# A change to a kernel

A Trainium2 kernel in raw Bass. Each change is traced through the code before it is run; then its result is given, and at the end why.

## The inputs

From the reference program:

~~~python
kernel_name = 'mk_xattn_seq_d2_seqx_r4_6e86c1'
~~~

The reference program's inputs, by name, type and shape:

~~~text
x: float32 [8, 256, 256]
ctx_1024: float32 [8, 256, 256]
mask_Bx1xSxS2_bk0: bool [8, 1, 256, 256]
mask_Bx1xSxS2_bf1: bool [8, 1, 256, 256]
mask_BxSxS2_ik1: int32 [8, 256, 256]
L0_xattn_sWq: float32 [256, 256]
L0_xattn_sbq: float32 [256]
L0_xattn_sWk: float32 [256, 256]
L0_xattn_sbk: float32 [256]
L0_xattn_sWv: float32 [256, 256]
L0_xattn_sbv: float32 [256]
L0_xattn_sWo: float32 [256, 256]
L0_xattn_sbo: float32 [256]
L0_xattn_cWq: float32 [256, 256]
L0_xattn_cbq: float32 [256]
L0_xattn_cWk: float32 [256, 256]
L0_xattn_cbk: float32 [256]
L0_xattn_cWv: float32 [256, 256]
L0_xattn_cbv: float32 [256]
L0_xattn_cWo: float32 [256, 256]
L0_xattn_cbo: float32 [256]
L0_xattn_W1: float32 [256, 1024]
L0_xattn_b1: float32 [1024]
L0_xattn_W2: float32 [1024, 256]
L0_xattn_b2: float32 [256]
L1_xattn_W_Q: float32 [256, 256]
L1_xattn_W_K: float32 [256, 256]
L1_xattn_W_V: float32 [256, 256]
L1_xattn_W_O: float32 [256, 256]
L1_xattn_gamma: float32 [256]
L1_xattn_beta: float32 [256]
~~~

## The kernel

This version passes the check below. Parts that the changes do not touch are left out, as marked.

~~~python
from contextlib import ExitStack
import numpy as np
import concourse.bass as bass
from concourse import mybir
P = 128
BATCH, TOKENS, WIDTH, HEADS, HIDDEN = 8, 256, 256, 16, 1024
HEAD = WIDTH // HEADS
STAGES = 3
UNITS = STAGES * BATCH
HALVES = WIDTH // P
PAIRS = HEADS // 2
PARTS = 3
HALF_ROWS = PARTS * HEAD
STACK_ROWS = 2 * HALF_ROWS
MAX_ROWS = STACK_ROWS + 4
BLOCKS = 2
BLOCK_PAIRS = PAIRS // BLOCKS
BLOCK_SLOTS = HEADS // BLOCKS
STACK_COPIES = 16 * 2 * PARTS
GROUPS = 4
LAG = 14
FIRST_T = HEADS - LAG
# ... lines 23 to 34 stand in the diff
BLOCKED = -2.0 ** 100
ALL_BLOCKED = TOKENS * BLOCKED
HUGE = 3.0e38
EPS = 1e-5
NEWTON = 3
NEWTON_OPS = 4 * NEWTON
F32 = mybir.dt.float32
F32R = mybir.dt.float32r
BF16 = mybir.dt.bfloat16
# ... lines 44 to 48 left out
class Unit:
    def __init__(self, n, n_min, p):
        self.n, self.p = n, p
        self.u = n * 2 + p
        self.u_min = 2 * n_min + p
        self.stage = self.u_min // BATCH
        self.valid = 0 <= self.u_min < UNITS
        self.batch = self.u - BATCH * self.stage
def reached(eng, sem, unit, per, count, back=0):
    least = per * (unit.u_min - back) + count
    if unit.u_min - back >= 0 and least > 0:
        eng.wait_ge(sem, unit.u * per + (count - per * back))
def landed(eng, sem, unit, per, back=0, count=None):
    if unit.u_min - 2 * back >= 0:
# ... lines 63 to 68 stand in the diff
STAGED = (2, 1, -2)
def steps():
    def work(i):
        out = []
        for par in range(2):
            for ahead in AHEAD:
                u = 2 * i + par + ahead
                has_stage = ahead in STAGED and 0 <= u < UNITS
                out.append((u // BATCH if has_stage else 0 <= u < UNITS, u >= 2))
        return out
    runs = []
    for i in range(-1, UNITS // 2 + 1):
# ... lines 81 to 85 left out
def run_steps(eng, body, before=None):
    for run, (first, end) in enumerate(steps()):
        if before and run in before:
# ... lines 89 to 108 left out
def build(nc, t):
    ctx = ExitStack()
    with ctx:
        def sb(name, shape, dt=F32):
            return ctx.enter_context(nc.sbuf_tensor(name, shape, dt))
        def sem(name):
            return ctx.enter_context(nc.semaphore(name))
        def sem2(name):
            return [sem(f"{name}{p}") for p in range(2)]
# ... lines 118 to 120 left out
        wo = [sb(f"wo{s}", [P, HALVES, WIDTH]) for s in range(STAGES)]
# ... lines 122 to 125 left out
        zero_col = sb("zero_col", [P, HALVES])
        b1 = sb("b1", [P, HIDDEN // P])
        b2 = sb("b2", [P, HALVES])
        gamma = sb("gamma", [P, WIDTH])
        beta = sb("beta", [P, WIDTH])
        ident = sb("ident", [P, P])
# ... lines 132 to 143 left out
        bias = two("bias", [P, HALVES, TOKENS], BF16)
# ... lines 145 to 159 left out
        sums = sb("sums", [P, GROUPS, TOKENS])
        rcp = sb("rcp", [P, HALVES, HEADS])
        res = two("res", [P, HALVES, TOKENS])
        hid = sb("hid", [P, HIDDEN // P, TOKENS])
        ctx_tok = hid[:, 0:HALVES]
        ctx_feat = hid[:, HALVES:2 * HALVES]
        stats = sb("stats", [P, HALVES, 6])
        aggr = sb("aggr", [P, HALVES, 2])
        var_eps = sb("var_eps", [P, HALVES])
        guess_bits = sb("guess_bits", [P, HALVES], I32)
        rstd = sb("rstd", [P, 2, HALVES])
        newton = sb("newton", [P, 3, HALVES])
        def bank(name):
            return ctx.enter_context(nc.psum_tensor(name, [P, 512], F32))
        ps_a = bank("ps_a")
        ps_s = [bank(f"ps_s{i}") for i in range(2)]
        ps_t = [bank(f"ps_t{i}") for i in range(2)]
        ps_o = bank("ps_o")
        ps_d = [bank(f"ps_d{i}") for i in range(2)]
        x_wait = nc.dram_tensor("x_wait", [UNITS, WIDTH, TOKENS], F32).ap()
        first_in = {c: sem(f"first_in_{c}") for c in "qkv"}
        cols_in, ident_in, signs_in, wo_in, sign_in, sign_set = (
            sem("cols_in"), sem("ident_in"), sem("signs_in"), sem("wo_in"), sem("sign_in"), sem("sign_set"))
        only_in, table_set = sem("only_in"), sem("table_set")
        late_in, last_in, ffn_in = sem("late_in"), sem("last_in"), sem("ffn_in")
        w_hi, w_lo_first, w_lo_late, x_hi, x_lo = sem("w_hi"), sem("w_lo_first"), sem("w_lo_late"), sem("x_hi"), sem("x_lo")
        const_set, ident_set, k_cols_set = sem("const_set"), sem("ident_set"), sem("k_cols_set")
        in_ready, mask_ready = sem2("in_ready"), sem2("mask_ready")
        stack_ready = [sem2(f"stack_ready_{j}_") for j in range(BLOCKS)]
        m_ready = [sem2(f"m_ready_{j}_") for j in range(BLOCKS)]
        res_ready, stored = sem2("res_ready"), sem2("stored")
        count_mm, q_mm, k_mm, v_mm = sem("count_mm"), sem("q_mm"), sem("k_mm"), sem("v_mm")
        m_turned, s_mm, t_mm, pv_mm = sem("m_turned"), sem("s_mm"), sem("t_mm"), sem("pv_mm")
        sums_turned, ctx_turned, o_mm = sem("sums_turned"), sem("ctx_turned"), sem("o_mm")
        hid_mm, ffn_mm = sem("hid_mm"), sem("ffn_mm")
        bias_set, bias_a_set, some_set, handed = sem("bias_set"), sem("bias_a_set"), sem("some_set"), sem("handed")
        q_out, k_out, v_out = sem("q_out"), sem("k_out"), sem("v_out")
        q_hi, k_hi, q_lo, k_lo, k_first_set = sem("q_hi"), sem("k_hi"), sem("q_lo"), sem("k_lo"), sem("k_first_set")
# ... lines 198 to 205 stand in the diff
        LATE = 3 + 2 + 2 + 2
        def col(stage, which):
            if stage == 2:
                return zero_col
            return cols[:, stage, "qkvo".index(which)]
        def landing(s, c):
            if s == 0:
                return probs[:, 0, "qkv".index(c)].rearrange("p (t e) -> p t e", t=HALVES)
            if s == 1:
                i = "qkv".index(c)
                return w1[:].rearrange("p t (n e) -> p (t n) e", e=WIDTH)[:, HALVES * i:HALVES * (i + 1)]
            return wo[0][:] if c == "k" else w_land[:]
# ... lines 218 to 221 left out
        def _(sp):
            def load(e):
                reached(sp, x_lo, e, 2, 2, back=1)
                apart(sp, sp_passed)
                x_in = t["x"][e.batch] if e.stage == 0 else x_wait[e.u]
# ... lines 227 to 229 left out
                if e.stage == 0:
                    for t_ in range(HALVES):
                        sp.dma_start(xq[:, t_], x_in[t_ * P:(t_ + 1) * P]).then_inc(in_ready[e.p], 16)
                else:
                    sp.dma_start(xq[:], feat(x_in)).then_inc(in_ready[e.p], 16)
                    sp.dma_start(xkv[:], feat(t["ctx"][e.batch])).then_inc(in_ready[e.p], 16)
# ... lines 236 to 243 left out
            def copy_stacks(a, j):
                reached(sp, t_mm, a, HEADS, BLOCK_SLOTS * (j + 1), back=2)
                apart(sp, sp_passed)
                for parts, stack, part, places, done in ((q_parts, q_stack, 0, (0, 1), q_hi), (q_parts, q_stack, 1, (2,), q_lo),
                                                         (k_parts, k_second, 0, (0, 2), k_hi), (k_parts, k_second, 1, (1,), k_lo)):
                    reached(sp, done, a, 1, 1)
                    apart(sp, sp_passed)
                    for c in places:
                        sp.dma_start(stack[j][a.p][2 * HEAD * c:2 * HEAD * (c + 1)].bitcast(F32),
                                     parts[:, part, j, :].bitcast(F32)).then_inc(stack_ready[j][a.p], 16)
            def copy_max(c, j):
                reached(sp, m_out, c, BLOCKS, j + 1)
                apart(sp, sp_passed)
                reached(sp, t_mm, c, HEADS, BLOCK_SLOTS * (j + 1), back=2)
                apart(sp, sp_passed)
                sp.dma_start(q_stack[j][c.p][STACK_ROWS:MAX_ROWS].bitcast(F32),
                             m_rows[:].bitcast(F32)).then_inc(m_ready[j][c.p], 16)
            def load_res(d):
                landed(sp, stored, d, 16, back=1)
                apart(sp, sp_passed)
# ... lines 264 to 272 stand in the diff
                    reached(sp, d_done, d, 1, 1)
                    apart(sp, sp_passed)
                    sp.dma_start(feat(x_wait[d.u + BATCH]), res[d.p][:]
                                 ).then_inc(stored[d.p], 16)
# ... lines 277 to 284 stand in the diff
                if a.valid:
                    copy_stacks(a, 0)
                if b.valid:
                    copy_max(b, 0)
                if a.valid:
                    copy_stacks(a, 1)
                if d.valid:
                    store(d)
            load(Unit(0, 0, 0))
            load_mask(Unit(0, 0, 0))
            sp.dma_start(cols[:], t["cols"]).then_inc(cols_in, 16)
# ... lines 296 to 301 stand in the diff
            def count_blocked(a, d):
                reached(pe, bias_a_set, a, 1, 1)
                reached(pe, k_out, a, HALVES, HALVES, back=1)
                if d.valid:
                    reached(pe, sums_out, d, BLOCKS, BLOCKS)
                for k in range(HALVES):
                    last = mm(ps_o[:, TOKENS:2 * TOKENS], ones[:], bias_a[:, k, :], start=(k == 0), stop=(k == HALVES - 1))
                last.then_inc(count_mm, 1)
            passes = [(k, left, right) for left, right in ((0, 0), (0, 1), (1, 0)) for k in range(HALVES)]
            def project(to, stationary, moving, done, m):
                for i, (k, left, right) in enumerate(passes):
                    last = mm(to[:, m * TOKENS:(m + 1) * TOKENS], stationary[:, left, k, m * P:(m + 1) * P],
                              moving[:, right, k, :], start=(i == 0), stop=(i == len(passes) - 1))
                if m == HALVES - 1:
                    last.then_inc(done, 1)
            def weights_ready(a, c):
                if a.u_min % BATCH == 0:
                    pe.wait_ge(w_lo_late if a.stage else w_lo_first, 3 * max(a.stage - 1, 0) + "qkv".index(c) + 1)
# ... lines 320 to 338 left out
            def scores(b, slot):
# ... lines 340 to 347 left out
                for q in range(HALVES):
                    last = mm(ps_s[slot % 2][:, q * TOKENS:(q + 1) * TOKENS],
# ... lines 350 to 352 left out
                last.then_inc(s_mm, 1)
            def turn_max(c, j, a):
                reached(pe, max_lo, c, BLOCKS, j + 1)
                to = ps_o if j else ps_a
# ... lines 357 to 367 left out
                for q in range(HALVES):
                    last = nc.tensor.transpose(to[0:4 * BLOCK_PAIRS, q * P:(q + 1) * P],
                                               mx_parts[:, q].bitcast(F32).rearrange("p h c r -> p (h c r)"), ident[:])
                last.then_inc(m_turned, 1)
            def scores_less_max(c, slot):
                j = block_of(slot)
                if slot == 0:
                    if c.u_min == 0:
# ... lines 376 to 378 left out
                if slot % BLOCK_SLOTS == 0:
                    landed(pe, m_ready[j], c, 16)
                reached(pe, exp_done, c, HEADS, slot - 1)
                if slot < 1:
                    reached(pe, exp_done, c, HEADS, HEADS + slot - 1, back=1)
                if not second(slot):
                    mm(ps_t[slot % 2][:], ident16[:], bias_c[c.p][:].rearrange("p t q -> p (t q)"), start=True, stop=False,
                       skip_group_check=True)
                k_stack = (k_second if second(slot) else k_first)[j][c.p]
                for k in range(HALVES):
                    last = mm(ps_t[slot % 2][:, k * TOKENS:(k + 1) * TOKENS],
                              k_stack[0:MAX_ROWS, pair_of(slot), k * P:(k + 1) * P],
# ... lines 391 to 412 stand in the diff
                    reached(pe, d_done, d, 1, 1, back=1)
                for g in range(GROUPS):
                    last = nc.tensor.transpose(ps_d[q][:, g * P:(g + 1) * P], sums[:, g, q * P:(q + 1) * P], ident[:])
                last.then_inc(sums_turned, 1)
            def turn_ctx(d):
                reached(pe, normed, d, 2, 2)
                for f in range(HALVES):
                    for q in range(HALVES):
                        last = nc.tensor.transpose(ps_d[0][:, f * TOKENS + q * P:f * TOKENS + (q + 1) * P],
                                                   ctx_tok[:, q, f * P:(f + 1) * P], ident[:])
                last.then_inc(ctx_turned, 1)
            def project_out(d, m):
                if m == 0:
                    reached(pe, ctx_out, d, HALVES, HALVES)
                w_out = wo[d.stage]
                if d.stage < 2:
                    for k in range(HALVES):
                        last = mm(ps_d[1][:, m * TOKENS:(m + 1) * TOKENS], w_out[:, k, m * P:(m + 1) * P],
                                  ctx_feat[:, k, :], start=(k == 0), stop=(k == HALVES - 1))
                else:
# ... lines 433 to 437 left out
                    for k in range(HALVES):
                        last = mm(ps_d[1][:, m * WIDTH + k * P:m * WIDTH + (k + 1) * P],
                                  res[d.p][:, k, m * P:(m + 1) * P], ident[:], start=False,
                                  stop=(k == HALVES - 1), skip_group_check=True)
                if m == HALVES - 1:
                    last.then_inc(o_mm, 1)
            def hidden(d, m2):
                if m2 == 0 and d.u_min == BATCH:
                    pe.wait_ge(ffn_in, 32)
                if m2 == 0:
                    pe.wait_ge(y_set, (d.batch + 1) * 2)
                elif m2 > 1:
                    pe.wait_ge(relu_done, d.batch * 8 + 2 * (m2 - 1))
                for m in range(2):
                    for k in range(HALVES):
                        o = (2 * m2 + m) * P
                        last = mm(ps_d[m2 % 2][:, m * TOKENS:(m + 1) * TOKENS], w1[:, k, o:o + P],
                                  res[d.p][:, k, :], start=(k == 0), stop=(k == HALVES - 1))
                last.then_inc(hid_mm, 1)
            def ffn_out(d, piece):
                m, part = divmod(piece, 2)
                if piece == 0:
                    pe.wait_ge(relu_done, (d.batch + 1) * 8)
                for k in range(4 * part, 4 * part + 4):
                    last = mm(ps_d[m][:, 0:TOKENS], w2[:, k, m * P:(m + 1) * P],
# ... lines 463 to 470 stand in the diff
                        count_blocked(a, d)
                    for j, of in ((0, b), (1, c)):
                        if of.valid and k == AT["pe_turn_max"][j]:
                            turn_max(of, j, a)
                    for q in range(HALVES):
                        if d.valid and k == AT["pe_turn_sums"][q]:
                            turn_sums(d, q)
                    for m in range(HALVES):
                        if a.valid and k == AT["pe_q"][m]:
                            project_q(a, m)
                    for m in range(HALVES):
                        if a.valid and k == AT["pe_k"][m]:
                            project_k(a, m)
                    for m in range(HALVES):
                        if a.valid and k == AT["pe_v"][m]:
                            project_v(a, m)
                    if b.valid:
                        scores(b, k)
                    if k < LAG and c.valid:
                        scores_less_max(c, k + FIRST_T)
                    if k >= LAG and b.valid:
                        scores_less_max(b, k - LAG)
# ... lines 493 to 498 stand in the diff
                    if d.valid and d.stage == 1:
                        for m2 in range(4):
                            if k == AT["pe_hidden"][m2]:
                                hidden(d, m2)
                        for piece in range(4):
                            if k == AT["pe_ffn_out"][piece]:
                                ffn_out(d, piece)
            def all_of_late():
# ... lines 507 to 510 left out
        def _(dve):
            nc.vector.memset(zero_col[:], 0.0).then_inc(const_set, 1)
# ... lines 513 to 515 left out
            for p in range(2):
                nc.vector.memset(v_c[p][:, :, :, HEAD:32], 1.0).then_inc(const_set, 1)
# ... lines 518 to 523 left out
            def take_q(a):
# ... lines 525 to 528 left out
                for m in range(HALVES):
                    nc.vector.scalar_tensor_tensor(out=qf[:, m], in0=ps_a[:, m * TOKENS:(m + 1) * TOKENS],
                                                   scalar=col(a.stage, "q")[:, m:m + 1], in1=some[:],
                                                   op0=ALU.add, op1=ALU.mult).then_inc(q_out, 1)
            def row_max(b, slot):
# ... lines 534 to 539 left out
                if second(slot):
                    nc.vector.tensor_reduce(mx[b.p][:, :, place[0], place[1], place[2]],
                                            ps_s[slot % 2][:].rearrange("p (t q) -> p t q", t=HALVES),
                                            AXIS.X, ALU.max).then_inc(max_set, 2)
                    return
                for q in range(HALVES):
                    at = ps_s[slot % 2][:, q * TOKENS:(q + 1) * TOKENS]
                    nc.vector.tensor_tensor_reduce(at, at, bias[b.p][:, q], 1.0, -HUGE, ALU.add, ALU.max,
                                                   mx[b.p][:, q, place[0], place[1], place[2]:place[2] + 1]
                                                   ).then_inc(max_set, 1)
            def set_max_lo(c, j):
                reached(dve, max_hi, c, BLOCKS, j + 1)
                nc.vector.tensor_tensor(mx_parts[:, :, :, 1], mx[c.p][:, :, j], mx_parts[:, :, :, 0].bitcast(F32),
                                        ALU.subtract).then_inc(max_lo, 1)
            def normalise(d, q):
# ... lines 555 to 561 left out
                to = ctx_tok[:, q].rearrange("p (s r) -> p s r", r=HEAD)
                nc.vector.tensor_tensor(to, of, rcp[:, q, :, None].broadcast_to([P, HEADS, HEAD]),
                                        ALU.mult).then_inc(normed, 1)
            def residual(d):
                reached(dve, o_mm, d, 1, 1)
                landed(dve, res_ready, d, 16)
                for m in range(HALVES):
                    out = nc.vector.scalar_tensor_tensor(out=res[d.p][:, m], in0=ps_d[1][:, m * TOKENS:(m + 1) * TOKENS],
                                                         scalar=col(d.stage, "o")[:, m:m + 1], in1=res[d.p][:, m],
                                                         op0=ALU.add, op1=ALU.add)
                    if d.stage == 1:
                        out.then_inc(y_set, 1)
                    else:
                        out.then_inc(d_done if m == HALVES - 1 else d_half_done, 1)
            def ffn_residual(d, m):
                dve.wait_ge(ffn_mm, d.batch * 2 + (m + 1))
                if m == 0:
                    dve.wait_ge(y_set, (d.batch + 1) * 2)
                out = nc.vector.scalar_tensor_tensor(out=res[d.p][:, m], in0=ps_d[m][:, 0:TOKENS],
                                                     scalar=b2[:, m:m + 1], in1=res[d.p][:, m],
# ... lines 582 to 590 stand in the diff
                    nc.vector.bn_aggr(aggr[:, m], stats[:, m]).then_inc(ln_aggr, 1)
                dve.wait_ge(ln_aggr, (d.batch + 1) * 2)
                nc.vector.tensor_scalar(var_eps[:], aggr[:, :, 1], EPS, None, ALU.add).then_inc(guess, 1)
                dve.wait_ge(guess, d.batch * 3 + 1)
                nc.vector.tensor_scalar(guess_bits[:], var_eps[:].bitcast(I32), 1, None,
                                        ALU.logical_shift_right).then_inc(guess, 1)
# ... lines 597 to 622 stand in the diff
                    nc.vector.tensor_tensor(w[0][c][:, 1], landing(0, c), w[0][c][:, 0].bitcast(F32), ALU.subtract
                                            ).then_inc(w_lo_first, 1)
                dve.wait_ge(cols_in, 16)
                dve.wait_ge(const_set, CONSTS)
                nc.vector.tensor_scalar(cols[:, :, 1], cols[:, :, 1], sign[:, 0:1], None, ALU.mult
                                        ).then_inc(k_cols_set, 1)
# ... lines 629 to 634 stand in the diff
                            set_max_lo(of, j)
                    if a.valid and k == AT["dve_some"]:
                        set_some(a)
                    for q in range(HALVES):
                        if d.valid and k == AT["dve_normalise"][q]:
                            normalise(d, q)
                    if a.valid and k == AT["dve_take_q"]:
                        take_q(a)
                    if b.valid:
                        row_max(b, k)
                    if d.valid and d.stage < 2 and k == AT["dve_residual"][d.stage]:
# ... lines 646 to 654 stand in the diff
            first_parts()
            run_steps(dve, step, {4: lambda: dve.wait_ge(late_in, 16 * LATE)})
        @block.scalar
        def _(act):
            def take_k(a):
                if a.u_min == 0:
                    act.wait_ge(k_cols_set, 1)
                reached(act, k_lo, a, 1, 1, back=1)
                apart(act, act_passed)
                reached(act, k_mm, a, 1, 1)
                for m in range(HALVES):
                    nc.scalar.activation(kf[:, m], ps_o[:, m * TOKENS:(m + 1) * TOKENS], ACT.Identity,
                                         bias=col(a.stage, "k")[:, m:m + 1], scale=sign[:, 0:1]).then_inc(k_out, 1)
            def part_k(a):
                reached(act, k_out, a, HALVES, HALVES)
                copied_before(a)
                nc.scalar.copy(k_parts[:, 0], kf[:]).then_inc(k_hi, 1)
# ... lines 672 to 675 left out
            def split_x(e):
                landed(act, in_ready, e, 32)
                reached(act, v_mm, e, 1, 1, back=1)
                if e.stage == 0:
                    nc.scalar.copy(xq_parts[:, 0], xq[:]).then_inc(x_hi, 2)
                else:
                    for x, parts in ((xq, xq_parts), (xkv, xkv_parts)):
                        nc.scalar.copy(parts[:, 0], x[:]).then_inc(x_hi, 1)
            def part_q(a):
                reached(act, q_out, a, HALVES, HALVES)
                copied_before(a)
                nc.scalar.copy(q_parts[:, 0], qf[:]).then_inc(q_hi, 1)
# ... lines 688 to 693 left out
            def set_max_hi(c, j):
                reached(act, max_set, c, 2 * HEADS, 2 * BLOCK_SLOTS * (j + 1))
                reached(act, m_turned, c, BLOCKS, j)
                nc.scalar.copy(mx_parts[:, :, :, 0], mx[c.p][:, :, j]).then_inc(max_hi, 1)
            def take_max(c, j):
# ... lines 699 to 703 left out
                nc.scalar.copy(m_rows[:], (ps_o if j else ps_a)[0:4 * BLOCK_PAIRS, 0:TOKENS]).then_inc(m_out, 1)
            def take_v(b):
                reached(act, v_mm, b, 1, 1)
                reached(act, pv_mm, b, BLOCKS, BLOCKS, back=2)
                nc.scalar.copy(v_c[b.p][:, :, :, 0:HEAD], ps_a[:].rearrange("p (m s r) -> p m s r", m=HALVES, r=HEAD)
                               ).then_inc(v_out, 1)
            def exp(c, slot):
                reached(act, t_mm, c, HEADS, slot + 1)
                if slot % BLOCK_SLOTS == 0:
                    reached(act, pv_mm, c, BLOCKS, block_of(slot) + 1, back=1)
                nc.scalar.activation(probs[:, block_of(slot), slot % BLOCK_SLOTS], ps_t[slot % 2][:], ACT.Exp,
                                     scale=SCALE).then_inc(exp_done, 1)
            def take_sums(c, half):
                reached(act, pv_mm, c, BLOCKS, half + 1)
                if half == 0:
                    reached(act, sums_turned, c, HALVES, HALVES, back=1)
                nc.scalar.copy(sums[:, 2 * half:2 * half + 2],
                               ps_o[:].rearrange("p (g q) -> p g q", g=2)).then_inc(sums_out, 1)
            def take_ctx(d):
                reached(act, ctx_turned, d, 1, 1)
                reached(act, o_mm, d, 1, 1, back=1)
                for f in range(HALVES):
                    nc.scalar.activation(ctx_feat[:, f], ps_d[0][:, f * TOKENS:(f + 1) * TOKENS], ACT.Identity,
                                         bias=col(d.stage, "v")[:, f:f + 1]).then_inc(ctx_out, 1)
            def relu(d, m2):
                act.wait_ge(hid_mm, d.batch * 4 + (m2 + 1))
# ... lines 730 to 736 stand in the diff
                    for j, of in ((0, b), (1, c)):
                        if of.valid and k == AT["act_max_hi"][j]:
                            set_max_hi(of, j)
                    for j, of in ((0, b), (1, c)):
                        if of.valid and k == AT["act_take_max"][j]:
                            take_max(of, j)
                    if d.valid and k == AT["act_take_ctx"]:
                        take_ctx(d)
                    if k < LAG and c.valid:
# ... lines 746 to 748 left out
                    if b.valid and k == AT["act_take_v"]:
                        take_v(b)
                    for j, of in ((0, a), (1, b)):
                        if of.valid and k == AT["act_k_first"][j]:
                            set_k_first(of, j)
                    if a.valid and k == AT["act_part_q"]:
# ... lines 755 to 769 left out
            act.dma_start(ident[:], t["ident"]).then_inc(ident_in, 16)
            act.dma_start(wo[0][:], feat(t["wo0"])).then_inc(wo_in, 16)
            act.wait_ge(const_set, CONSTS)
            nc.scalar.activation(mx[0][:, 0, 0, 0], zero_col[:, 0:1].broadcast_to([P, BLOCK_PAIRS]), ACT.Exp).then_inc(table_set, 1)
            act.wait_ge(table_set, 1)
            for c in "qkv":
                act.wait_ge(first_in[c], 16)
                nc.scalar.copy(w[0][c][:, 0], landing(0, c)).then_inc(w_hi, 1)
            def split_stage(s, which, landed_, count):
                def split():
                    act.wait_ge(landed_, 16 * count)
                    for c in which:
                        nc.scalar.copy(w[s % 2][c][:, 0], landing(s, c)).then_inc(w_hi, 1)
                return split
            def load_ffn():
                act.wait_ge(w_lo_late, 3)
                for to, name in ((w1, "w1"), (w2, "w2")):
                    act.dma_start(to[:], feat(t[name])).then_inc(ffn_in, 16)
# ... lines 788 to 790 left out
        def _(pool):
            def lo_x(e):
                for i, (x, parts) in enumerate(((xq, xq_parts), (xkv, xkv_parts))[0:1 if e.stage == 0 else 2]):
                    reached(pool, x_hi, e, 2, 2 if e.stage == 0 else i + 1)
                    nc.gpsimd.tensor_tensor(parts[:, 1], x[:], parts[:, 0].bitcast(F32), ALU.subtract
                                            ).then_inc(x_lo, 2 if e.stage == 0 else 1)
# ... lines 797 to 806 left out
            def set_bias_a(e):
# ... lines 808 to 812 left out
                nc.gpsimd.tensor_scalar(bias_a[:], raw[:, 0], is_, BLOCKED, ALU.is_equal, ALU.mult).then_inc(bias_a_set, 1)
            def set_bias(a):
# ... lines 815 to 818 left out
                nc.gpsimd.tensor_scalar(bias[a.p][:], raw[:, 1], is_, BLOCKED, ALU.is_equal, ALU.mult).then_inc(bias_set, 1)
# ... lines 820 to 824 left out
            def rstd_of(d):
                pool.wait_ge(guess, (d.batch + 1) * 3)
                for i in range(NEWTON):
                    now, new = rstd[:, i % 2], rstd[:, (i + 1) % 2]
                    done = d.batch * NEWTON_OPS + 4 * i
                    nc.gpsimd.tensor_tensor(newton[:, 0], now, now, ALU.mult).then_inc(rstd_set, 1)
                    pool.wait_ge(rstd_set, done + 1)
                    nc.gpsimd.tensor_tensor(newton[:, 1], newton[:, 0], var_eps[:], ALU.mult).then_inc(rstd_set, 1)
                    pool.wait_ge(rstd_set, done + 2)
                    apart(pool, pool_passed)
                    nc.gpsimd.tensor_scalar(newton[:, 2], newton[:, 1], -0.5, 1.5, ALU.mult, ALU.add
                                            ).then_inc(rstd_set, 1)
                    pool.wait_ge(rstd_set, done + 3)
                    nc.gpsimd.tensor_tensor(new, newton[:, 2], now, ALU.mult).then_inc(rstd_set, 1)
                    pool.wait_ge(rstd_set, done + 4)
            def step(e, a, b, c, d):
                for k in range(HEADS):
                    if a.valid and k == AT["pool_bias"]:
                        set_bias(a)
                    if a.valid and k == AT["pool_lo_q"]:
# ... lines 845 to 851 stand in the diff
                    if e.valid and k == AT["pool_x_lo"]:
                        if e.u_min == 0:
                            lo_x(e)
                            set_bias_a(e)
                        else:
                            set_bias_a(e)
                            lo_x(e)
            nc.gpsimd.dma_start(only_first[:], t["only_first"]).then_inc(only_in, 16)
            nc.gpsimd.dma_start(res[0][0:2 * 4 * BLOCK_PAIRS, 0], t["max_sign"]).then_inc(sign_in, 16)
            def set_signs():
                pool.wait_ge(sign_in, 16)
                nc.gpsimd.tensor_copy(max_sign[:], res[0][0:2 * 4 * BLOCK_PAIRS, 0]).then_inc(sign_set, 1)
                pool.wait_ge(sign_set, 1)
                apart(pool, pool_passed)
                for p in range(2):
                    for j in range(BLOCKS):
                        for version, k_stack in enumerate((k_first, k_second)):
                            rows = slice(version * 4 * BLOCK_PAIRS, (version + 1) * 4 * BLOCK_PAIRS)
                            nc.gpsimd.dma_start(k_stack[j][p][STACK_ROWS:MAX_ROWS].bitcast(F32), max_sign[rows].bitcast(F32)
                                                ).then_inc(signs_in, 16)
            def split_stage(s, which):
                for c in which:
                    part = w[s % 2][c]
# ... lines 875 to 884 left out
            def last_kv():
                split_stage(2, "q")
                pool.wait_ge(w_lo_late, 4)
                pool.wait_ge(o_mm, BATCH)
                apart(pool, pool_passed)
                load_last("kv")
            def load_late():
                for c in "qkv":
                    nc.gpsimd.dma_start(landing(1, c), feat(t[f"w{c}1"])).then_inc(late_in, 16)
                for s in range(1, STAGES):
                    nc.gpsimd.dma_start(wo[s][:], feat(t[f"wo{s}"])).then_inc(late_in, 16)
                for to, name in ((b1, "b1"), (b2, "b2")):
                    nc.gpsimd.dma_start(to[:], t[name]).then_inc(late_in, 16)
                for to, name in ((gamma, "gamma"), (beta, "beta")):
                    nc.gpsimd.dma_start(to[:], t[name].broadcast_to([P, WIDTH])).then_inc(late_in, 16)
# ... lines 900 to 943 left out
~~~

## The check

Each version is built for the chip and then run in the instruction-level simulator with its race detector on. The run must end, and the outputs must be finite and agree with the reference within bounds. A version can fail by a data race, a semaphore race, a deadlock, NaN or inf, wrong values, a read of memory that it has not written, or a refusal by the build. The simulator fills memory that was never written with NaN and refuses most reads of bytes that still belong to an earlier tile.

## Change 1, to the kernel above

~~~diff
--- before.py
+++ after.py
@@ -23,12 +23,13 @@
 AT = {
     "pe_turn_sums": (3, 3), "dve_normalise": (3, 3), "pe_turn_ctx": 5, "act_take_ctx": 5,
     "pe_project_out": ((7, 7), (6, 6), (6, 6)), "dve_residual": (8, 7), "dve_norm": 7, "pool_rstd": 9,
-    "dve_norm_out": (11, 14, 15), "pe_hidden": (9, 10, 10, 11), "act_relu": (9, 10, 10, 11),
+    "dve_norm_out": 13, "pe_hidden": (9, 10, 10, 11), "act_relu": (9, 10, 10, 11),
     "pe_ffn_out": (12, 13, 14, 14), "dve_ffn_residual": (14, 15),
     "act_max_hi": (8, 0), "dve_max_lo": (9, 1), "pe_turn_max": (10, 3), "act_take_max": (10, 3),
     "pe_weigh": (8, 0), "act_take_sums": (9, 1),
     "pool_bias": 1, "pool_hand_over": 14, "pool_bias_t": 14, "pe_count": 3, "dve_some": 3,
     "pe_q": (4, 4), "dve_take_q": 4, "act_part_q": 5, "pool_lo_q": 6, "pe_k": (5, 5), "act_take_k": 6, "act_part_k": (7, 6, 6), "pool_lo_k": 8,
+    "pe_last_sums": 10, "dve_last_normalise": 10, "pe_last_ctx": 12, "pe_last_weigh": 12, "pe_last_residual": 13,
     "act_k_first": (13, 4), "pe_v": (12, 13), "act_take_v": 1, "act_x_hi": 14, "pool_x_lo": 14,
 }
 SCALE = HEAD ** -0.5
@@ -63,6 +64,8 @@
         eng.wait_ge(sem[unit.p], (unit.n - back) * per + (per if count is None else count))
 def previous(unit):
     return Unit(unit.n - (1 - unit.p), (unit.u_min - 1) // 2, 1 - unit.p)
+def is_last(unit):
+    return unit.u_min == UNITS - 1
 def apart(eng, sem):
     eng.sem_inc(sem, 1)
 AHEAD = (2, 1, 0, -1, -2)
@@ -198,8 +201,11 @@
         max_set, max_hi, max_lo, m_out = sem("max_set"), sem("max_hi"), sem("max_lo"), sem("m_out")
         exp_done, sums_out, ctx_out, relu_done = sem("exp_done"), sem("sums_out"), sem("ctx_out"), sem("relu_done")
         rcp_set, normed, y_set, d_half_done = sem("rcp_set"), sem("normed"), sem("y_set"), sem("d_half_done")
-        d_done, ln_stats, ln_aggr, ln_gamma, ln_out = (
-            sem("d_done"), sem("ln_stats"), sem("ln_aggr"), sem("ln_gamma"), sem("ln_out"))
+        d_done, ln_stats, ln_aggr, ln_out = (
+            sem("d_done"), sem("ln_stats"), sem("ln_aggr"), sem("ln_out"))
+        last_pv, last_sums, last_turned, last_normed = sem("last_pv"), sem("last_sums"), sem("last_turned"), sem("last_normed")
+        last_rcp, last_ctx_turned, last_ctx_out = sem("last_rcp"), sem("last_ctx_turned"), sem("last_ctx_out")
+        last_o_mm, last_newton, last_stored = sem("last_o_mm"), sem("last_newton"), sem("last_stored")
         dve_passed, act_passed, sp_passed = sem("dve_passed"), sem("act_passed"), sem("sp_passed")
         guess, rstd_set, pool_passed = sem("guess"), sem("rstd_set"), sem("pool_passed")
         CONSTS, SIGNS = 6, 4 * BLOCKS
@@ -264,9 +270,15 @@
                 x_in = t["x"][d.batch] if d.stage == 0 else x_wait[d.u]
                 sp.dma_start(res[d.p][:], feat(x_in)).then_inc(res_ready[d.p], 16)
             def store(d):
-                if d.stage == 2:
+                if is_last(d):
+                    for m in range(HALVES):
+                        sp.wait_ge(ln_out, HALVES * d.batch + m + 1)
+                        apart(sp, sp_passed)
+                        sp.dma_start(t["out"][d.batch][m * P:(m + 1) * P], res[d.p][:, m]
+                                     ).then_inc(stored[d.p] if m else last_stored, 16)
+                elif d.stage == 2:
                     eng_out = t["out"][d.batch].rearrange("(t p) e -> p t e", p=P)
-                    sp.wait_ge(ln_out, d.batch + 1)
+                    sp.wait_ge(ln_out, HALVES * (d.batch + 1))
                     apart(sp, sp_passed)
                     sp.dma_start(eng_out, res[d.p][:]).then_inc(stored[d.p], 16)
                 else:
@@ -277,8 +289,10 @@
             def step(e, a, b, c, d):
                 if c.valid:
                     copy_max(c, 1)
-                if d.valid:
+                if d.valid and not is_last(d):
                     load_res(d)
+                if c.valid and is_last(c):
+                    load_res(c)
                 if e.valid and e.u_min > 0:
                     load(e)
                     load_mask(e)
@@ -296,6 +310,7 @@
             run_steps(sp, step)
             for p in range(2):
                 sp.wait_ge(stored[p], 16 * UNITS // 2)
+            sp.wait_ge(last_stored, 16)
         @block.tensor
         def _(pe):
             mm = nc.tensor.matmul
@@ -391,22 +406,23 @@
                               q_stack[j][c.p][0:MAX_ROWS, pair_of(slot), :], start=False, stop=(k == HALVES - 1),
                               skip_group_check=True)
                 last.then_inc(t_mm, 1)
-            def weigh_values(c, j, ahead):
-                reached(pe, exp_done, c, HEADS, BLOCK_SLOTS * (j + 1))
+            def weigh_values(c, j, ahead, groups=(0, 1)):
+                reached(pe, exp_done, c, HEADS, BLOCK_SLOTS * j + 4 * (groups[-1] + 1))
                 if j == 0:
                     reached(pe, v_out, c, 1, 1)
                     reached(pe, m_out, c, BLOCKS, BLOCKS)
                     if ahead.valid:
                         reached(pe, k_out, ahead, HALVES, HALVES)
                 reached(pe, sums_out, c, BLOCKS, j)
-                for g in range(2):
+                to = ps_t[0] if groups == (1,) else ps_o
+                for g in groups:
                     for k in range(HALVES):
                         for i in range(4):
-                            last = mm(ps_o[32 * i:32 * i + 32, g * TOKENS:(g + 1) * TOKENS],
+                            last = mm(to[32 * i:32 * i + 32, g * TOKENS:(g + 1) * TOKENS],
                                       v_c[c.p][:, k, BLOCK_SLOTS * j + 4 * g + i, :],
                                       probs[:, j, 4 * g + i, k * TOKENS:(k + 1) * TOKENS],
                                       start=(k == 0), stop=(k == HALVES - 1), tile_position=(0, 32 * i))
-                last.then_inc(pv_mm, 1)
+                last.then_inc(pv_mm if groups[-1] == 1 else last_pv, 1)
             def turn_sums(d, q):
                 if q == 0:
                     reached(pe, sums_out, d, 2, 2)
@@ -463,8 +479,56 @@
                               hid[:, k, :], start=(k == 0), stop=(k == HIDDEN // P - 1))
                 if part == 1:
                     last.then_inc(ffn_mm, 1)
+            def turn_last_sums(c, groups):
+                reached(pe, max_set, c, 2 * HEADS, 2 * HEADS)
+                if groups[0] == 0:
+                    reached(pe, sums_out, c, BLOCKS, 1)
+                else:
+                    pe.wait_ge(last_sums, groups[0] - 1)
+                    pe.wait_ge(last_normed, HALVES)
+                for q in range(HALVES):
+                    for g in groups:
+                        last = nc.tensor.transpose(ps_s[q][:, g * P:(g + 1) * P], sums[:, g, q * P:(q + 1) * P], ident[:])
+                last.then_inc(last_turned, 1)
+            def turn_last_ctx(c, f):
+                pe.wait_ge(last_normed, HALVES * (f + 1))
+                reached(pe, m_out, c, BLOCKS, BLOCKS)
+                reached(pe, v_out, c, 1, 1)
+                for q in range(HALVES):
+                    last = nc.tensor.transpose(ps_a[:, f * TOKENS + q * P:f * TOKENS + (q + 1) * P],
+                                               ctx_tok[:, q, f * P:(f + 1) * P], ident[:])
+                last.then_inc(last_ctx_turned, 1)
+            def last_residual(c):
+                landed(pe, res_ready, c, 16)
+                reached(pe, ctx_out, c, HALVES, HALVES, back=1)
+                for m in range(HALVES):
+                    for k in range(HALVES):
+                        mm(ps_d[0][:, m * WIDTH + k * P:m * WIDTH + (k + 1) * P],
+                           res[c.p][:, k, m * P:(m + 1) * P], ident[:], start=(m == 0 and k == 0), stop=False,
+                           skip_group_check=True)
+            def last_out(d, k):
+                pe.wait_ge(last_ctx_out, k + 1)
+                for m in range(HALVES):
+                    last = mm(ps_d[0][:, m * WIDTH:(m + 1) * WIDTH], ctx_feat[:, k, m * P:(m + 1) * P],
+                              wo[d.stage][:, k, :], start=False, stop=(k == HALVES - 1), skip_group_check=True)
+                    if k == HALVES - 1:
+                        last.then_inc(last_o_mm, 1)
+            def finish(d):
+                weigh_values(d, 1, d, (1,))
+                for g in (2, 3):
+                    turn_last_sums(d, (g,))
+                last_out(d, 0)
+                turn_last_ctx(d, 1)
+                last_out(d, 1)
             def step(e, a, b, c, d):
+                if d.valid and is_last(d):
+                    finish(d)
+                    return
                 for k in range(HEADS):
+                    if c.valid and is_last(c) and k == AT["pe_last_sums"]:
+                        turn_last_sums(c, (0, 1))
+                    if c.valid and is_last(c) and k == AT["pe_last_ctx"]:
+                        turn_last_ctx(c, 0)
                     if d.valid and k == AT["pe_turn_ctx"]:
                         turn_ctx(d)
                     if a.valid and k == AT["pe_count"]:
@@ -493,6 +557,10 @@
                     for j, of in ((0, c), (1, d)):
                         if of.valid and k == AT["pe_weigh"][j]:
                             weigh_values(of, j, a)
+                    if c.valid and is_last(c) and k == AT["pe_last_weigh"]:
+                        weigh_values(c, 1, a, (0,))
+                    if c.valid and is_last(c) and k == AT["pe_last_residual"]:
+                        last_residual(c)
                     for m in range(HALVES):
                         if d.valid and k == AT["pe_project_out"][d.stage][m]:
                             project_out(d, m)
@@ -582,9 +650,13 @@
                                                      op0=ALU.add, op1=ALU.add)
                 out.then_inc(d_done if m == HALVES - 1 else d_half_done, 1)
             def norm(d):
-                reached(dve, o_mm, d, 1, 1)
+                out_sum = ps_d[0 if is_last(d) else 1]
                 for m in range(HALVES):
-                    nc.vector.bn_stats(stats[:, m], ps_d[1][:, m * WIDTH:(m + 1) * WIDTH]).then_inc(ln_stats, 1)
+                    if is_last(d):
+                        dve.wait_ge(last_o_mm, m + 1)
+                    else:
+                        reached(dve, o_mm, d, 1, 1)
+                    nc.vector.bn_stats(stats[:, m], out_sum[:, m * WIDTH:(m + 1) * WIDTH]).then_inc(ln_stats, 1)
                 for m in range(HALVES):
                     dve.wait_ge(ln_stats, d.batch * 2 + (m + 1))
                     apart(dve, dve_passed)
@@ -597,26 +669,45 @@
                 dve.wait_ge(guess, d.batch * 3 + 2)
                 nc.vector.tensor_scalar(rstd[:, 0].bitcast(I32), guess_bits[:], -1.0, float(0x5F3759DF),
                                         ALU.mult, ALU.add).then_inc(guess, 1)
-            def norm_out(d, part):
-                dve.wait_ge(rstd_set, (d.batch + 1) * NEWTON_OPS)
-                if part == 0:
-                    landed(dve, res_ready, d, 16)
-                    for m in range(HALVES):
-                        out = nc.vector.tensor_scalar(res[d.p][:, m], ps_d[1][:, m * WIDTH:(m + 1) * WIDTH],
-                                                      aggr[:, m, 0:1], rstd[:, NEWTON % 2, m:m + 1],
-                                                      ALU.subtract, ALU.mult)
-                        out.then_inc(d_done if m == HALVES - 1 else d_half_done, 1)
-                elif part == 1:
-                    reached(dve, d_done, d, 1, 1)
-                    reached(dve, d_half_done, d, 1, 1)
-                    nc.vector.tensor_tensor(res[d.p][:], res[d.p][:],
-                                            gamma[:, None, :].broadcast_to([P, HALVES, WIDTH]),
-                                            ALU.mult).then_inc(ln_gamma, 1)
-                else:
-                    dve.wait_ge(ln_gamma, d.batch + 1)
-                    nc.vector.tensor_tensor(res[d.p][:], res[d.p][:],
-                                            beta[:, None, :].broadcast_to([P, HALVES, WIDTH]),
-                                            ALU.add).then_inc(ln_out, 1)
+                landed(dve, res_ready, d, 16)
+                for m in range(HALVES):
+                    nc.vector.scalar_tensor_tensor(out=res[d.p][:, m], in0=out_sum[:, m * WIDTH:(m + 1) * WIDTH],
+                                                   scalar=aggr[:, m, 0:1], in1=gamma[:], op0=ALU.subtract, op1=ALU.mult
+                                                   ).then_inc(d_done if m == HALVES - 1 else d_half_done, 1)
+            def last_rstd(d):
+                dve.wait_ge(guess, (d.batch + 1) * 3)
+                for i in range(NEWTON):
+                    now, new = rstd[:, i % 2], rstd[:, (i + 1) % 2]
+                    nc.vector.scalar_tensor_tensor(out=newton[:, 0], in0=now, scalar=-0.5, in1=now, op0=ALU.mult, op1=ALU.mult
+                                                   ).then_inc(last_newton, 1)
+                    dve.wait_ge(last_newton, 3 * i + 1)
+                    nc.vector.tensor_tensor(newton[:, 1], newton[:, 0], var_eps[:], ALU.mult).then_inc(last_newton, 1)
+                    dve.wait_ge(last_newton, 3 * i + 2)
+                    nc.vector.scalar_tensor_tensor(out=new, in0=newton[:, 1], scalar=1.5, in1=now, op0=ALU.add, op1=ALU.mult
+                                                   ).then_inc(last_newton, 1)
+                    dve.wait_ge(last_newton, 3 * i + 3)
+            def norm_out(d):
+                if not is_last(d):
+                    dve.wait_ge(rstd_set, (d.batch + 1) * NEWTON_OPS)
+                reached(dve, d_done, d, 1, 1)
+                reached(dve, d_half_done, d, 1, 1)
+                for m in range(HALVES):
+                    nc.vector.scalar_tensor_tensor(out=res[d.p][:, m], in0=res[d.p][:, m], scalar=rstd[:, NEWTON % 2, m:m + 1],
+                                                   in1=beta[:], op0=ALU.mult, op1=ALU.add).then_inc(ln_out, 1)
+            def normalise_last(c, f):
+                dve.wait_ge(last_turned, 1 if f == 0 else 3)
+                heads = slice(BLOCK_SLOTS * f, BLOCK_SLOTS * (f + 1))
+                if f == 0:
+                    reached(dve, ctx_turned, c, 1, 1, back=1)
+                for q in range(HALVES):
+                    by_head = ps_s[q][:].rearrange("p (s c) -> p s c", c=32)
+                    nc.vector.reciprocal(rcp[:, q, heads], by_head[:, heads, HEAD]).then_inc(last_rcp, 1)
+                for q in range(HALVES):
+                    by_head = ps_s[q][:].rearrange("p (s c) -> p s c", c=32)
+                    dve.wait_ge(last_rcp, HALVES * f + q + 1)
+                    nc.vector.tensor_tensor(ctx_tok[:, q].rearrange("p (s r) -> p s r", r=HEAD)[:, heads],
+                                            by_head[:, heads, 0:HEAD], rcp[:, q, heads, None].broadcast_to([P, BLOCK_SLOTS, HEAD]),
+                                            ALU.mult).then_inc(last_normed, 1)
             def first_parts():
                 for i, c in enumerate("qkv"):
                     dve.wait_ge(w_hi, i + 1)
@@ -629,6 +720,12 @@
                 dve.wait_ge(ident_in, 16)
                 nc.vector.tensor_copy(ident16[:], ident[:]).then_inc(ident_set, 1)
             def step(e, a, b, c, d):
+                if d.valid and is_last(d):
+                    normalise_last(d, 1)
+                    norm(d)
+                    last_rstd(d)
+                    norm_out(d)
+                    return
                 for k in range(HEADS):
                     for j, of in ((0, b), (1, c)):
                         if of.valid and k == AT["dve_max_lo"][j]:
@@ -646,9 +743,10 @@
                         residual(d)
                     if d.valid and d.stage == 2 and k == AT["dve_norm"]:
                         norm(d)
-                    for part in range(3):
-                        if d.valid and d.stage == 2 and k == AT["dve_norm_out"][part]:
-                            norm_out(d, part)
+                    if c.valid and is_last(c) and k == AT["dve_last_normalise"]:
+                        normalise_last(c, 0)
+                    if d.valid and d.stage == 2 and k == AT["dve_norm_out"]:
+                        norm_out(d)
                     for m in range(HALVES):
                         if d.valid and d.stage == 1 and k == AT["dve_ffn_residual"][m]:
                             ffn_residual(d, m)
@@ -730,7 +828,22 @@
                 for m in range(2):
                     nc.scalar.activation(hid[:, 2 * m2 + m], ps_d[m2 % 2][:, m * TOKENS:(m + 1) * TOKENS], ACT.Relu,
                                          bias=b1[:, 2 * m2 + m:2 * m2 + m + 1]).then_inc(relu_done, 1)
+            def take_last_sums(g):
+                nc.scalar.copy(sums[:, g], (ps_o if g == 2 else ps_t[0])[:, (g - 2) * TOKENS:(g - 1) * TOKENS]).then_inc(last_sums, 1)
+            def take_last_ctx(f):
+                act.wait_ge(last_ctx_turned, f + 1)
+                nc.scalar.activation(ctx_feat[:, f], ps_a[:, f * TOKENS:(f + 1) * TOKENS], ACT.Identity,
+                                     bias=zero_col[:, f:f + 1]).then_inc(last_ctx_out, 1)
             def step(e, a, b, c, d):
+                if d.valid and is_last(d):
+                    act.wait_ge(last_pv, 1)
+                    take_last_sums(2)
+                    reached(act, o_mm, d, 1, 1, back=1)
+                    take_last_ctx(0)
+                    reached(act, pv_mm, d, BLOCKS, BLOCKS)
+                    take_last_sums(3)
+                    take_last_ctx(1)
+                    return
                 for k in range(HEADS):
                     if d.valid and k == AT["act_take_sums"][1]:
                         take_sums(d, 1)
@@ -845,7 +958,7 @@
                         lo_q(a)
                     if a.valid and k == AT["pool_lo_k"]:
                         lo_k(a)
-                    if d.valid and d.stage == 2 and k == AT["pool_rstd"]:
+                    if d.valid and d.stage == 2 and not is_last(d) and k == AT["pool_rstd"]:
                         rstd_of(d)
                     if a.valid and k == AT["pool_hand_over"]:
                         hand_over(a)
~~~

### Trace

1. The diff, in order.
   - `AT`: `dve_norm_out` becomes one slot (13), and five `*_last_*` slots are added.
   - `is_last`: true for `u_min == 23`.
   - Semaphores: `ln_gamma` goes and ten `last_*` names come.
   - SP: `store` splits the last unit's output by half; `ln_out` now counts two per unit; `load_res` for the last unit moves one step earlier; a final wait on `last_stored` is added.
   - PE: `weigh_values` gains `groups`. New `turn_last_sums` (`ps_s`), `turn_last_ctx` (`ps_a`), `last_residual` and `last_out` (`ps_d[0]`), and `finish`.
   - DVE: `norm` is rewritten, with new `last_rstd`, `norm_out` and `normalise_last`.
   - ACT: `take_last_sums`, `take_last_ctx` and an early return in `step`.
   - Pool: `rstd_of` is skipped for the last unit.

2. Which steps see the last unit? With offsets (2, 1, 0, -1, -2), unit 23 is `c` at centre 24 (i = 12, par 0), where `d` is 22. It is `d` at centre 25. `work(11)` has u = 23 staged at par 0 and `work(12)` has none, so the two tuples differ and i = 12 cannot merge with i = 11. `is_last` through `u_min` is therefore exact.

3. SP. `load_res(c)` waits `stored[1] >= (11-1)*16+16 = 176`, which is the 11 stores up to unit 21, issued at centre 23. `x_wait[23]` came from unit 15, an earlier store on the same semaphore. The last store waits `ln_out` 15 and then 16 (batch 7). Half 0 raises `last_stored` to 16 and half 1 raises `stored[1]` to 192 = 16*24//2. Both final waits can be met, and each has its own semaphore.

4. Weighted values. At centre 24, k = 8, block 0 raises `pv_mm` to 47. At k = 12, group 0 of block 1 waits `exp_done` for 8+4 = 12 slots and `sums_out` 47, writes `ps_o[:, 0:256]` and raises `last_pv` to 1. In `finish`, group 1 waits for all 16 exponentials, so ACT has finished with `ps_t[0]`. It writes `ps_t[0][:, 256:512]` and raises `pv_mm` to 48. ACT reads exactly those two ranges for g = 2 and g = 3. `sums[:, 2]` had its last reader in `turn_sums(22)`, which `take_sums(c, 0)` already waited for through `sums_turned`.

5. Turning the sums. `turn_last_sums(c, (0, 1))` waits `max_set` for the whole unit, so DVE has left both `ps_s` banks, and `b` is invalid, so no scores follow. It also waits `sums_out` 47. `last_turned` becomes 1.
   Columns are g*128+32*i+r, so `heads` 0:8 is columns 0:256, as `normalise_last(c, 0)` reads. That function waits `ctx_turned` 23, which clears the old reader of `ctx_tok`.
   Groups 2 and 3 write columns 256:512 of the same banks. Can they meet DVE in the bank? `pe.wait_ge(last_normed, HALVES)` keeps them apart, and DVE re-enters only at `last_turned` 3.

6. Turning the context. `turn_last_ctx(c, 0)` waits `last_normed` 2, `m_out` 48 and `v_out` 24, so `ps_a` is free. ACT reads `ps_a[:, 0:256]` and raises `last_ctx_out` to 1. PE writes `ps_a[:, 256:512]` only after `last_out(d, 0)` has waited for that value, so this bank is ordered too. ACT's wait `o_mm >= 23` protects `ctx_feat` from `project_out(22)`.

7. Is there a cycle at centre 25?
   - PE: weigh group 1, turn 2 (`last_sums` 1), turn 3 (`last_sums` 2), `last_out` 0 (`last_ctx_out` 1), turn context 1 (`last_normed` 4), `last_out` 1 (`last_ctx_out` 2).
   - ACT: sums 2, context 0 (turned at centre 24), sums 3 (`pv_mm` 48), context 1.
   - DVE: `last_turned` 3, then `last_o_mm`.

   Every wait names something issued earlier in this chain, so no deadlock follows.

8. Accumulation in `ps_d[0]`. `last_residual` waits `res_ready[1]` 192 and `ctx_out` 46, so ACT has left the bank. Only its first matmul has `start=True`; it clears the bank's bits, and the three other 128-column pieces overwrite clear bits. `last_out` adds onto set bits. Token rows and feature columns match in both products, so the sum is right.

9. Who reads `ps_d[0]` next? `last_out(d, 1)` issues two matmuls:
   `last = mm(ps_d[0][:, m * WIDTH:(m + 1) * WIDTH], ...)`, then `last.then_inc(last_o_mm, 1)` for each m.
   For m = 0 it writes columns 0:256 and raises `last_o_mm` to 1. For m = 1 it writes columns 256:512 and raises it to 2.
   `norm` runs `dve.wait_ge(last_o_mm, m + 1)` and then `nc.vector.bn_stats(stats[:, m], out_sum[:, m * WIDTH:(m + 1) * WIDTH])` with `out_sum = ps_d[0]`.
   At m = 0 DVE starts after value 1. PE has no wait between its two matmuls, so the m = 1 matmul is in flight or about to start.
   The columns are disjoint, but does that help? `ps_d[0]` is `[P, 512]` fp32, which is 2048 bytes and exactly one bank, and both accesses cover all 128 partitions. The Trainium skill's page "PSUM — Partial Sum Buffer" says a TensorE write and a VectorE read of one bank and quadrant at once raise `PSUM_COLLISION`, disjoint columns included, and that guarding must go by bank and quadrant rather than by address.

10. Could another wait order that pair? DVE's previous instructions are `normalise_last(d, 1)`, which ends after `last_turned` 3, before PE's `last_out` calls. PE waits on nothing DVE does after `last_normed` 4. Nothing makes the m = 1 matmul finish before `bn_stats` 0, or start after it. The same page has matmuls complete in program order, which covers m = 0 but says nothing for m = 1. The finding stands: an unordered PE write and DVE read of one bank.
    The ordinary path differs: `project_out` increments `o_mm` only at `m == HALVES - 1`, so DVE enters that bank after both halves.

11. The remaining arithmetic. Ordinary `norm` computes (x - mean)*gamma and `norm_out` multiplies by rstd and adds beta, which is the same function as before. `d_done` and `d_half_done` are waited before `res` is reread. `last_rstd` computes (-0.5*y*y*v + 1.5)*y with waits 1 to 9 and ends in `rstd[:, 1]`, the slot `NEWTON % 2` names. Pool's last use of `newton` and `var_eps` was covered by DVE's `rstd_set` wait for batch 6. Values would be correct and finite.

12. Weighing. Counts, lifetimes and values close. The one fault is the early `bn_stats` on `ps_d[0]` while the second half's matmul goes into the same bank. It lies on the ordinary schedule, since PE issues the two matmuls back to back. The forecast is a race report on that PSUM bank near the end of the run. The remaining doubt is whether the detector judges PSUM by bank or by bytes.

Verdict before the run: it fails with a data race (chance of passing: 20 in 100).

### Result

The version failed with a data race.

~~~text
PsumBankConflict: PSUM bank conflict (core 0): DVE READ(ps_d0) and the earlier PE WRITE(ps_d0) both use PSUM bank 6, partitions 0-31, and nothing orders them: the earlier instruction is PE instruction #4176 and engine DVE is only synchronized with PE instructions through #4175.
Prior Instruction I-6818 :  PE Matmult out=[dt.float32@ps_d0_set+256:[[512, 128], [1, 256]]] in=[dt.float32@wo2_set+256:[[512, 128], [1, 256]], dt.float32@hid_set+896:[[2048, 128], [1, 128]]] start_tensor_calc=False stop_tensor_calc=True tile_size=(128, 128) tile_position=(0, 0)  update:S[last_o_mm]++1
Current Instruction I-9033 : DVE BNStats wait:S[last_o_mm]>=1 out=[dt.float32@stats_set:[[12, 128], [1, 6]]] in=[dt.float32@ps_d0_set:[[512, 128], [1, 256]]]  update:S[ln_stats]++1
~~~

## Trying a fix

Step 9 found it: PE instruction #4176 is the m = 1 matmul at `ps_d0_set+256`, while `BNStats` waits only `last_o_mm` >= 1, hence synchronization through #4175. DVE must wait for both bank-6 halves, `HALVES`, before its first read.

~~~diff
--- before.py
+++ after.py
@@ -654,5 +654,5 @@
                 for m in range(HALVES):
                     if is_last(d):
-                        dve.wait_ge(last_o_mm, m + 1)
+                        dve.wait_ge(last_o_mm, HALVES)
                     else:
                         reached(dve, o_mm, d, 1, 1)
~~~

PE raises `last_o_mm` to 2 without waiting on `norm`, so the larger wait can be met, and it follows the last write of `ps_d[0]`. Both `bn_stats` calls and the later scaled reads then come after it. Counts and space stay the same. A later fault in `last_rstd`, `norm_out` or the split store could still have been hidden; their waits recount correctly. Chance of passing: 88 in 100.

The patched version passed the check.

The run confirms the cause: with the wait raised to `HALVES`, the check passes; nothing was run on a chip. The patch cures the fault, because both `bn_stats` calls now follow the last matmul into `ps_d[0]`. It gives up the overlap of the first `bn_stats` with the second half's matmul, so the increment at m = 0 no longer releases a reader.

## Why change 1 failed

The deciding rule, given by the Trainium skill's PSUM page and enforced by the check, is that two engines must be ordered by bank and quadrant, not by address. In the kernel before the change, `project_out` raised `o_mm` only at `m == HALVES - 1`, which kept DVE out until both halves were written. A chip would be harmed if the accesses coincide: the same page gives `PSUM_COLLISION`, status 1004 and wrong read data, even for disjoint columns (not run).

The trace in hindsight. The forecast was right. Steps 9 and 10 decided it: step 9 paired the two accesses and computed that `ps_d[0]` is exactly one bank, and step 10 showed that no other wait orders them. Step 2's remark on merging runs rests partly on left-out lines of `steps`, and its "has none" holds for par 0 only: at par 1, `ahead` = -2 stages u = 23 in `work(12)`, though the tuples still differ at par 0. Step 10's "before PE's `last_out` calls" holds for the end of `normalise_last(d, 1)` only against `last_out(d, 1)`, which follows the wait for `last_normed` 4; `last_out(d, 0)` does not wait for it, and the finding does not depend on that. The doubt left in step 12, whether the detector judges by bank or by bytes, is settled: it reports disjoint columns of one bank. The closures in steps 3 to 8 and 11 are supported by the patched version, which keeps those lines, the `ps_d[0]` layout of step 8 included, and passes.

To carry over. When a change splits one completion count into one per half so that a reader can start early, check whether the halves share a PSUM bank and a 32-partition quadrant. If they do and the reader is on another engine than the writer, the reader must wait for the last write there, or the later write must wait for the read, or the halves need separate banks or quadrants.
